# Reordering and halving the last row tile's output work (down projection, residual add, store) and shifting the attention-output normalisation steps

A Trainium2 kernel in raw Bass, reviewed for correctness before it was run.

## The reference

~~~python
import numpy as np
import jax
import jax.numpy as jnp
def _softmax(x, axis=-1):
    return jax.nn.softmax(x, axis=axis)
def _gelu(x):
    return jax.nn.gelu(x, approximate=True)
def _silu(x):
    return jax.nn.silu(x)
def _sigmoid(x):
    return jax.nn.sigmoid(x)
def _layernorm(x, axis=-1, eps=1e-05):
    m = jnp.mean(x, axis=axis, keepdims=True)
    v = jnp.var(x, axis=axis, keepdims=True)
    return (x - m) / jnp.sqrt(v + eps)
def _scatter_add(tgt, idx, src, axis=0):
    return tgt.at[idx].add(src)
def _segment_sum(src, seg, n):
    return jax.ops.segment_sum(src, seg, n)
kernel_name = 'mk_prb_d1_jaxref_r8_1b20d5'
def setup_inputs(seed: int=0):
    np.random.seed(seed)
    _w = jnp.asarray
    def _L0_attn_setup():
        import jax, jax.numpy as jnp
        import numpy as np
        HIDDEN = 512
        N_HEADS = 32
        N_KV_HEADS = 8
        HEAD_DIM = HIDDEN // N_HEADS
        N_REP = N_HEADS // N_KV_HEADS
        KV_DIM = N_KV_HEADS * HEAD_DIM
        def _kaiming_uniform(key, out_f, in_f):
            bound = 1.0 / np.sqrt(in_f)
            return jax.random.uniform(key, (out_f, in_f), jnp.float32, -bound, bound)
        def bitnet_linear(x, weight, scale_param):
            s = jnp.maximum(jnp.mean(jnp.abs(weight), axis=1), 1e-08)
            binary_w = jnp.sign(weight / s[:, None])
            y = jnp.einsum('bsi,oi->bso', x, binary_w)
            y = y * (s * scale_param)[None, None, :]
            return jnp.nan_to_num(y, nan=0.0, posinf=1000000.0, neginf=-1000000.0)
        key = jax.random.key(seed)
        ks = jax.random.split(key, 5)
        return {'hidden_states': jax.random.normal(ks[0], (1, 256, HIDDEN), jnp.float32), 'q_weight': _kaiming_uniform(ks[1], HIDDEN, HIDDEN), 'q_scale': jnp.ones((HIDDEN,), jnp.float32), 'k_weight': _kaiming_uniform(ks[2], KV_DIM, HIDDEN), 'k_scale': jnp.ones((KV_DIM,), jnp.float32), 'v_weight': _kaiming_uniform(ks[3], KV_DIM, HIDDEN), 'v_scale': jnp.ones((KV_DIM,), jnp.float32), 'o_weight': _kaiming_uniform(ks[4], HIDDEN, HIDDEN), 'o_scale': jnp.ones((HIDDEN,), jnp.float32)}
    _L0_attn_in = _L0_attn_setup()
    def _L0_ffn_setup():
        import jax, jax.numpy as jnp
        import numpy as np
        H, FF = (512, 1792)
        B, S = (4, 256)
        key = jax.random.key(seed)
        ks = jax.random.split(key, 7)
        x = jax.random.normal(ks[0], (B, S, H), dtype=jnp.float32)
        gate_t = jax.random.randint(ks[1], (FF, H), -1, 2, dtype=jnp.int32)
        up_t = jax.random.randint(ks[2], (FF, H), -1, 2, dtype=jnp.int32)
        down_t = jax.random.randint(ks[3], (H, FF), -1, 2, dtype=jnp.int32)
        gate_s = jax.random.uniform(ks[4], (FF,), jnp.float32, 0.01, 0.1)
        up_s = jax.random.uniform(ks[5], (FF,), jnp.float32, 0.01, 0.1)
        down_s = jax.random.uniform(ks[6], (H,), jnp.float32, 0.01, 0.1)
        return {'x': x, 'gate_t': gate_t, 'up_t': up_t, 'down_t': down_t, 'gate_s': gate_s, 'up_s': up_s, 'down_s': down_s}
    _L0_ffn_in = _L0_ffn_setup()
    _d = {'L0_attn_hidden_states': _L0_attn_in['hidden_states'], 'L0_attn_q_weight': _L0_attn_in['q_weight'], 'L0_attn_q_scale': _L0_attn_in['q_scale'], 'L0_attn_k_weight': _L0_attn_in['k_weight'], 'L0_attn_k_scale': _L0_attn_in['k_scale'], 'L0_attn_v_weight': _L0_attn_in['v_weight'], 'L0_attn_v_scale': _L0_attn_in['v_scale'], 'L0_attn_o_weight': _L0_attn_in['o_weight'], 'L0_attn_o_scale': _L0_attn_in['o_scale'], 'L0_ffn_gate_t': _L0_ffn_in['gate_t'], 'L0_ffn_up_t': _L0_ffn_in['up_t'], 'L0_ffn_down_t': _L0_ffn_in['down_t'], 'L0_ffn_gate_s': _L0_ffn_in['gate_s'], 'L0_ffn_up_s': _L0_ffn_in['up_s'], 'L0_ffn_down_s': _L0_ffn_in['down_s']}
    _x0 = _d['L0_attn_hidden_states']
    _d['L0_attn_hidden_states'] = jax.random.normal(jax.random.fold_in(jax.random.key(seed), 1), (1, 1024, 512), dtype=_x0.dtype)
    del _x0
    return _d
def reference(L0_attn_hidden_states, L0_attn_q_weight, L0_attn_q_scale, L0_attn_k_weight, L0_attn_k_scale, L0_attn_v_weight, L0_attn_v_scale, L0_attn_o_weight, L0_attn_o_scale, L0_ffn_gate_t, L0_ffn_up_t, L0_ffn_down_t, L0_ffn_gate_s, L0_ffn_up_s, L0_ffn_down_s):
    def _L0_attn_ref(hidden_states, q_weight, q_scale, k_weight, k_scale, v_weight, v_scale, o_weight, o_scale):
        import jax, jax.numpy as jnp
        import numpy as np
        HIDDEN = 512
        N_HEADS = 32
        N_KV_HEADS = 8
        HEAD_DIM = HIDDEN // N_HEADS
        N_REP = N_HEADS // N_KV_HEADS
        KV_DIM = N_KV_HEADS * HEAD_DIM
        def _kaiming_uniform(key, out_f, in_f):
            bound = 1.0 / np.sqrt(in_f)
            return jax.random.uniform(key, (out_f, in_f), jnp.float32, -bound, bound)
        def bitnet_linear(x, weight, scale_param):
            s = jnp.maximum(jnp.mean(jnp.abs(weight), axis=1), 1e-08)
            binary_w = jnp.sign(weight / s[:, None])
            y = jnp.einsum('bsi,oi->bso', x, binary_w)
            y = y * (s * scale_param)[None, None, :]
            return jnp.nan_to_num(y, nan=0.0, posinf=1000000.0, neginf=-1000000.0)
        b, s, _ = hidden_states.shape
        q = bitnet_linear(hidden_states, q_weight, q_scale)
        k = bitnet_linear(hidden_states, k_weight, k_scale)
        v = bitnet_linear(hidden_states, v_weight, v_scale)
        q = q.reshape(b, s, N_HEADS, HEAD_DIM).transpose(0, 2, 1, 3)
        k = k.reshape(b, s, N_KV_HEADS, HEAD_DIM).transpose(0, 2, 1, 3)
        v = v.reshape(b, s, N_KV_HEADS, HEAD_DIM).transpose(0, 2, 1, 3)
        k = jnp.repeat(k, N_REP, axis=1)
        v = jnp.repeat(v, N_REP, axis=1)
        scores = jnp.einsum('bhqd,bhkd->bhqk', q, k) / np.sqrt(HEAD_DIM)
        attn = jax.nn.softmax(scores, axis=-1)
        out = jnp.einsum('bhqk,bhkd->bhqd', attn, v)
        out = out.transpose(0, 2, 1, 3).reshape(b, s, HIDDEN)
        return bitnet_linear(out, o_weight, o_scale)
    def _L0_ffn_ref(x, gate_t, up_t, down_t, gate_s, up_s, down_s):
        import jax, jax.numpy as jnp
        import numpy as np
        H, FF = (512, 1792)
        B, S = (4, 256)
        Bb, Ss, Hh = x.shape
        x_flat = x.reshape(Bb * Ss, Hh)
        gate_w = gate_t.astype(jnp.float32) * gate_s[:, None]
        up_w = up_t.astype(jnp.float32) * up_s[:, None]
        down_w = down_t.astype(jnp.float32) * down_s[:, None]
        gate_out = x_flat @ gate_w.T
        up_out = x_flat @ up_w.T
        hidden = jax.nn.silu(gate_out) * up_out
        out_flat = hidden @ down_w.T
        return out_flat.reshape(Bb, Ss, -1)
    x = L0_attn_hidden_states
    xn = _layernorm(x, axis=-1)
    x = x + _L0_attn_ref(xn, L0_attn_q_weight, L0_attn_q_scale, L0_attn_k_weight, L0_attn_k_scale, L0_attn_v_weight, L0_attn_v_scale, L0_attn_o_weight, L0_attn_o_scale) + _L0_ffn_ref(xn, L0_ffn_gate_t, L0_ffn_up_t, L0_ffn_down_t, L0_ffn_gate_s, L0_ffn_up_s, L0_ffn_down_s)
    return x
_drawn_inputs = setup_inputs
def setup_inputs(seed=0):
    import zlib
    import numpy as np
    out = dict(_drawn_inputs(seed))
    spreads = {'L0_attn_q_scale': (1.0, 0.6),
     'L0_attn_k_scale': (1.0, 0.6),
     'L0_attn_v_scale': (1.0, 0.6),
     'L0_attn_o_scale': (1.0, 0.6)}
    factors = {'L0_attn_q_weight': 8.0,
     'L0_attn_k_weight': 8.0,
     'L0_attn_v_weight': 8.0,
     'L0_attn_o_weight': 8.0}
    for name, (base, spread) in spreads.items():
        noise = np.random.default_rng([zlib.crc32(name.encode()), seed]).standard_normal(out[name].shape)
        drawn = base * np.exp(spread * noise) if base else spread * noise
        out[name] = jnp.asarray(drawn.astype(out[name].dtype))
    for name, factor in factors.items():
        out[name] = (out[name] * factor).astype(out[name].dtype)
    return out
~~~

## The kernel before

This version passed the check below.

Parts that the change does not touch are left out, as marked.

~~~python
from contextlib import ExitStack
import concourse.bass as bass
from concourse import mybir
F32 = mybir.dt.float32
F16 = mybir.dt.float16
I32 = mybir.dt.int32
U8 = mybir.dt.uint8
ALU = mybir.AluOpType
ACT = mybir.ActivationFunctionType
AX = mybir.AxisListType
RMAX = bass.bass_isa.ReduceOp.max
P = 128
D = 16
EPS = 1e-5
SMALL = 1e-8
HUGE = 1e6
VTOP = 16384.0
TINY = 1e-30
EXPONENT = 0x7F800000
POW_MIN, POW_MAX = 2.0 ** -126, 2.0 ** 126
Q_GAIN = 16.0
LIFT = 16384.0
def layer_kernel(nc, x, wq, wk, wv, wo, sq, sk, sv, so, gate, up, down, sg, su, sd, out,
                 q_scratch, k_scratch, o_scratch, r_scratch):
    T, H = x.shape
    HC = H // P
    TT = T // P
    HALF = T // 2
    NH, NKV = wq.shape[1] // D, wk.shape[1] // D
    KV = NKV * D
    REP = NH // NKV
    FT = gate.shape[0]
    QT = NH * D // P
    HPT = P // D
    TERMS = 3
    KROWS = TERMS * D
    SROWS = KROWS + 2
    HI = P // 2
    LN = TT // 2
    UNITS = REP * HALF // P
    NQKV = (NH + 2 * NKV) * D
    SCALE = float(D) ** -0.5
    NG = NKV
    NP = NG // 2
    STEPS = 2 * TT
    FU = 2 * FT
    assert KV == P and HC * P == H and QT * P == NH * D and TT % 4 == 0
    K_, V_ = "k", "v"
    PROJ = [K_, 0, V_] + list(range(1, QT))
    pe_order = ("F0 S0 P0 Z0 P1 Z1 P2 Z2 P3 F1 F2 S1 F3 P4 F4 P5 F5 F6 F7 F8 F9 A0 F10 A1 F11 A2 A3 F12 "
                "A4 A5 F13 A6 A7 F14 A8 A9 F15 A10 A11 F16 A12 A13 F17 A14 A15 F18 T0 A16 F19 A17 A18 F20 "
                "A19 A20 F21 A21 A22 F22 A23 A24 F23 A25 A26 F24 A27 A28 F25 A29 A30 F26 A31 F27 ")
    dve_order = ("S0 Z0 F0 g0 Z1 G0 Z2 X0 Z3 g1 G1 F1 E2 X1 F2 S1 g2 F3 G2 F4 V2 g3 F5 G3 F6 X3 g4 F7 G4 "
                 "F8 X4 g5 F9 G5 F10 A0 X5 A1 F11 A2 A3 F12 A4 A5 F13 A6 A7 F14 A8 A9 F15 A10 A11 F16 A12 "
                 "A13 F17 A14 A15 F18 A16 F19 A17 A18 F20 A19 A20 F21 A21 A22 F22 A23 A24 F23 A25 A26 "
                 "F24 A27 A28 F25 A29 A30 F26 A31 F27 ")
    act_order = ("F0 E0 W0 E1 X0 F1 X1 F2 E3 F3 F4 V2 E4 F5 F6 X3 E5 F7 F8 X4 F9 F10 X5 F11 F12 F13 F14 "
                 "F15 F16 F17 F18 T0 F19 F20 F21 F22 F23 F24 F25 F26 F27 ")
    def steps_of(order):
        return [(step[0], int(step[1:])) for step in order.split()]
    pe_order, dve_order, act_order = steps_of(pe_order), steps_of(dve_order), steps_of(act_order)
    T_AT = [n for kind, n in pe_order[:pe_order.index(("T", 0))] if kind == "F"][-1]
    assert T_AT % 2 == 0 and len(PROJ) == 6
    assert pe_order.index(("T", 0)) > pe_order.index(("A", UNITS - 1))
    for order in (pe_order, dve_order):
        assert [n for kind, n in order if kind == "F"] == list(range(FU))
        assert [n for kind, n in order if kind == "A"] == list(range(2 * UNITS))
    assert [n for kind, n in act_order if kind == "F"] == list(range(FU))
    VY = PROJ.index(V_) % 2
    V_AT = [n for kind, n in dve_order[:dve_order.index(("V", PROJ.index(V_)))] if kind == "F"][-2]
    WF_BUFS = 4
    NORM = [(t, 0, T) for t in range(QT - 1)] + [(QT - 1, 0, HALF), (QT - 1, HALF, HALF)]
    NU = len(NORM)
    O_INVERT, O_NORM, O_SPLIT = [15, 19, 23, 27], [17, 21, 25, 29], [18, 22, 26, 30]
    FILL = 4
    FILLS = [(i, f, part) for i in range(FILL) for f in range(FT) for part in range(2)]
    D_OUT = [20, 24, 28]
    tail = "O0 C0 O1 C1 O2 C2 O3 D4 D5 O4 O5 D6 O6 D7 O7"
    tail = [(step[0], int(step[1:])) for step in tail.split()]
    T_STEP = 1
    BLOCK = TT * REP
    ROUND = [0, 2, 1, 3]
    def key_tile(r, j):
        return (j + (TT // 2) * (r >= REP // 2)) % TT
    def entry(j, i):
        e = j * REP + i
        e += j > T_STEP
        return e
    def score_bank(e):
        return 4 + e % 3
    T_ENTRY = (T_STEP + 1) * REP
    assert (BLOCK + 1) % 3 == 0
    def exps_before(e):
        return e - 2 if e - 3 < T_ENTRY else max(e - 3, T_ENTRY)
    def at(gp, s):
        gp = gp + s // (2 * STEPS)
        s = s % (2 * STEPS)
        return gp, s // STEPS, s % STEPS // TT, s % TT
    with ExitStack() as ctx:
        def sb(name, shape, dt):
            return ctx.enter_context(nc.sbuf_tensor(name, shape, dt))
        def sem(name):
            return ctx.enter_context(nc.semaphore(name))
        ps = ctx.enter_context(nc.psum_tensor("ps", [P, 8, 512], F32))
        def bank_pair(r):
            return ps[:, 2 * r:2 * r + 2, :].rearrange("p b n -> p (b n)")
        ident = sb("ident", [P, P], F32)
        ones = sb("ones", [P, P], F32)
# ... lines 109 to 290 left out
        def _(sp):
# ... lines 292 to 301 left out
            def load_shift(v, par, hf):
                sp.wait_ge(shift_ready, v + 1)
                for low in (0, HI):
                    for part in range(2):
                        row = low + KROWS + part
                        dst = qst[row:row + 1, par, hf].rearrange("p h n -> p (h n)")
                        sp.dma_start(dst, shp[:, hf, part, :]).then_inc(shift_loaded[par][hf], 16)
            def load_weights(w_, c0, loaded):
                sp.dma_start(wt[:, :, c0:c0 + w_.shape[1]], w_.rearrange("(c p) o -> p c o", p=P)).then_inc(loaded, 16)
            sp.sem_inc(rows_free, 2)
            sp.sem_inc(scores_free, 3)
# ... lines 313 to 316 left out
            for i in range(TT):
                sp.dma_start(xin[:, i, :], x_v[i]).then_inc(x_loaded[i], 16)
            load_weights(wk, NH * D, wk_loaded)
            load_weights(wq, 0, wq_loaded)
            load_weights(wv, NH * D + KV, wv_loaded)
            sp.dma_start(wot[:, :, :], wo.rearrange("(c p) o -> p c o", p=P)).then_inc(wo_loaded, 16)
            splits = 0
            for what in PROJ:
                if what == V_:
                    continue
                splits += 1
                sp.wait_ge(split_done, splits)
                if what == K_:
                    for term, part in enumerate([0, 0, 1]):
                        sp.dma_start(k_scratch[:, term], parts[:, 0, part, :]).then_inc(parts_stored[0], 16)
                    sp.wait_ge(parts_stored[0], 16 * TERMS)
                    sp.wait_ge(kones_ready, 2)
                    for par in range(2):
                        load_keys(kA, kA_loaded, par, par)
                        load_keys(kB, kB_loaded, par, par)
                else:
                    for term, part in enumerate([0, 1, 0]):
                        sp.dma_start(q_scratch[what * HPT:(what + 1) * HPT, term],
                                     parts[:, (splits - 1) % 2, part, :]).then_inc(parts_stored[(splits - 1) % 2], 16)
                    if what == 0:
                        sp.wait_ge(mag_ready, 2)
                        sp.wait_ge(parts_stored[1], 16 * TERMS)
                        for g in range(2):
                            for hf in range(2):
                                load_queries(g, g, hf)
            sp.wait_ge(parts_stored[0], 16 * TERMS * ((QT + 2) // 2))
            sp.wait_ge(parts_stored[1], 16 * TERMS * ((QT + 1) // 2))
            load_shift(0, 0, 0)
            def half_ended(gp, s, last):
                _, par, hf, _ = at(gp, s - 1)
                v = gp * 4 + s // TT - 1
                g = gp * 2 + par
                if not last:
                    sp.wait_ge(scores_ready, (v + 1) * REP * TT)
                    load_queries(g + 2, par, hf)
                    if hf == 0:
                        sp.wait_ge(rows_ready, (g + 1) * 2 * UNITS)
                        load_keys(kA, kA_loaded, g + 2, par)
                    else:
                        load_keys(kB, kB_loaded, g + 2, par)
                if not last or par == 0:
                    load_shift(v + 2, 1 - par, hf)
                sp.wait_ge(pv_free, v + 3)
                sp.dma_start(o_scratch[bass.ds(g * (REP * 2 * D), REP * 2 * D), hf * HALF:(hf + 1) * HALF],
                             osb[:, hf, :]).then_inc(osb_free[hf], 16)
            load_shift(1, 0, 1)
            for gp in range(NP - 1):
                for s in range(TT, 2 * STEPS + 1, TT):
                    half_ended(gp, s, False)
            for s in range(TT, 2 * STEPS + 1, TT):
                half_ended(NP - 1, s, True)
                if s >= STEPS + TT:
                    normalize_io(sp, QT - 1 + (s - STEPS - TT) // TT)
            for kind, i in tail:
                if kind == "O":
                    sp.wait_ge(out_ready, i + 1)
                    sp.dma_start(out.rearrange("(i p) h -> i p h", p=P)[i], ffn[i]).then_inc(out_stored, 16)
            sp.wait_ge(out_stored, 16 * TT)
        @block.gpsimd
        def _(pool):
            def add_residual(i):
                pool.wait_ge(ff_ready, i + 1)
                pool.wait_ge(res_loaded[i % 3], 16 * (i // 3 + 1))
                nc.gpsimd.tensor_tensor(ffn[i], ffn[i], res[:, i % 3, :], ALU.add).then_inc(res_added, 1)
            def load_ffn(f):
                pool.dma_start(wf[:, f % WF_BUFS, 0, :], gate[f]).then_inc(wf_loaded[f % WF_BUFS], 16)
                pool.dma_start(wf[:, f % WF_BUFS, 1, :], up[f]).then_inc(wf_loaded[f % WF_BUFS], 16)
            nc.gpsimd.memset(ident[:, :], 0.0).then_inc(pool_step, 1)
            pool.wait_ge(pool_step, 1)
            nc.gpsimd.affine_select(out=ident[:, :], in_=ident[:, :], compare_op=ALU.not_equal, fill=1.0, base=0,
                                    pattern=[[-1, P]], channel_multiplier=1).then_inc(consts_ready, 1)
            nc.gpsimd.memset(ones[:, :], 1.0).then_inc(consts_ready, 1)
            load_ffn(0)
            nc.gpsimd.memset(pick[:, :, :], 0.0).then_inc(pool_step, 1)
            nc.gpsimd.memset(own[:, :], 1.0).then_inc(pool_step, 1)
            pool.wait_ge(pool_step, 3)
            nc.gpsimd.affine_select(out=pick[:, :, :], in_=pick[:, :, :], compare_op=ALU.not_equal, fill=1.0, base=0,
                                    pattern=[[-D, 2 * QT], [0, REP], [-1, D]],
                                    channel_multiplier=1).then_inc(pick_ready, 1)
            nc.gpsimd.affine_select(out=own[:, :], in_=own[:, :], compare_op=ALU.is_ge, fill=0.0, base=0,
                                    pattern=[[-D, HPT]], channel_multiplier=1).then_inc(pool_step, 1)
            pool.wait_ge(pool_step, 4)
            nc.gpsimd.affine_select(out=own[:, :], in_=own[:, :], compare_op=ALU.is_ge, fill=0.0, base=D - 1,
                                    pattern=[[D, HPT]], channel_multiplier=-1).then_inc(pick_ready, 1)
            nc.gpsimd.memset(vext[:, :, :, :], 1.0).then_inc(consts_ready, 1)
            def magnitudes(sums, part):
                pool.wait_ge(abs_ready, part + 1)
                n = HC * sums.shape[-1] // 4
                of = absolute[:, 0:HC * n].rearrange("p (c n) -> p c n", c=HC)
                nc.gpsimd.tensor_tensor(of[:, 0:2, :], of[:, 0:2, :], of[:, 2:4, :], ALU.add).then_inc(mag_step, 1)
                pool.wait_ge(mag_step, part + 1)
                nc.gpsimd.tensor_tensor(sums, of[:, 0, :], of[:, 1, :], ALU.add).then_inc(mag_ready, 1)
            pool.wait_ge(x_loaded[TT - 1], 16)
            for f in range(1, WF_BUFS):
                load_ffn(f)
            magnitudes(mags, 0)
            pool.wait_ge(gain_ready, 1)
            nc.gpsimd.partition_all_reduce(gain[:, 1:2], gain[:, 0:1], P, RMAX).then_inc(gmax_ready, 1)
            def hidden_low(w):
                f, hf = w // 2, w % 2
                pool.wait_ge(hhi_ready, w + 1)
                nc.gpsimd.tensor_tensor(hlo[:, f, hf * HALF:(hf + 1) * HALF], hb[:, w % 2, :],
                                        hhi[:, f, hf * HALF:(hf + 1) * HALF], ALU.subtract).then_inc(hlo_ready, 1)
            magnitudes(omags, 1)
            def split_max(v, hf):
                pool.wait_ge(max_taken, v + 1)
                nc.gpsimd.tensor_tensor(shp[:, hf, 0, :], mxs[:, :], ones[0:UNITS, :], ALU.mult).then_inc(shift_step, 1)
                pool.wait_ge(shift_step, v + 1)
                nc.gpsimd.tensor_tensor(shp[:, hf, 1, :], mxs[:, :], shp[:, hf, 0, :], ALU.subtract).then_inc(shift_ready, 1)
            for w in range(FU):
                f, hf = w // 2, w % 2
                if w == T_AT + 1:
                    split_max(0, 0)
                if hf == 0 and 1 <= f <= FT - WF_BUFS:
                    pool.wait_ge(up_ready, w)
                    load_ffn(f + WF_BUFS - 1)
                if w == V_AT:
                    pool.wait_ge(vmax_ready, 1)
                    nc.gpsimd.partition_all_reduce(vg[:, 1:2], vg[:, 0:1], P, RMAX).then_inc(vred_ready, 1)
                if w == FU - 1:
                    pool.wait_ge(vext_ready, 1)
                    nc.gpsimd.tensor_copy(vcur[:, 0, :, :], vext[:, :, 0, :]).then_inc(vcur_ready, 1)
                hidden_low(w)
            pool.dma_start(wd[:, :, :], down.rearrange("(f p) h -> p f h", p=P)).then_inc(wd_loaded, 16)
            def next_values(g, par):
                pool.wait_ge(probs_free, 2 + STEPS * g)
                nc.gpsimd.tensor_copy(vcur[:, 1 - par, :, :],
                                      vext[:, :, bass.ds(g + 1, 1), :].rearrange("p k g d -> p k (g d)")).then_inc(vcur_ready, 1)
# ... lines 450 to 461 left out
            for i in range(TT):
                if i >= 3:
                    pool.wait_ge(res_added, i - 2)
                pool.dma_start(res[:, i % 3, :], x_v[i]).then_inc(res_loaded[i % 3], 16)
                if i >= 2:
                    add_residual(i - 2)
# ... lines 468 to 470 left out
        def _(act):
# ... lines 472 to 482 left out
            def absolute_weights():
# ... lines 484 to 486 left out
                act.wait_ge(wv_loaded, 16)
                nc.scalar.activation(of, wt, ACT.Abs).then_inc(abs_ready, 1)
            for b in range(TT // LN):
                act.wait_ge(stats_ready, LN * (b + 1))
# ... lines 491 to 498 left out
            act.dma_start(sob[:, :], so.to_broadcast([P, H])).then_inc(sob_loaded, 16)
            act.dma_start(dsb[:, :], sd.to_broadcast([P, H])).then_inc(dsb_loaded, 16)
            def hidden_high(n):
                f, hf = n // 2, n % 2
                act.wait_ge(h_ready, n + 1)
                nc.scalar.copy(hhi[:, f, hf * HALF:(hf + 1) * HALF], hb[:, n % 2, :]).then_inc(hhi_ready, 1)
            def take_max(v, bank):
                act.wait_ge(maxT_ready, v + 1)
# ... lines 507 to 509 left out
            for kind, n in act_order:
# ... lines 511 to 533 left out
                elif kind == "X":
                    splits += 1
                    act.wait_ge(guarded, 2 * n + 2)
                    act.wait_ge(out_factors_ready, 1 if PROJ[n] == K_ else 2)
                    if splits > 2:
                        act.wait_ge(parts_stored[(splits - 1) % 2], 16 * TERMS * ((splits - 1) // 2))
# ... lines 540 to 602 left out
        def _(dve):
# ... lines 604 to 682 left out
            for kind, n in dve_order:
# ... lines 684 to 728 left out
                elif kind == "S":
# ... lines 730 to 733 left out
                    dve.wait_ge(dsb_loaded, 16)
                    nc.vector.tensor_scalar(dsb[:, :], dsb[:, :], gain[:, 2:3], None, ALU.mult).then_inc(dsb_ready, 1)
                elif kind == "g":
                    dve.wait_ge(y_ready, n + 1)
# ... lines 738 to 756 left out
                elif kind == "F":
# ... lines 758 to 762 left out
                    nc.vector.scalar_tensor_tensor(out=hb[:, n % 2, :], in0=ps[:, 5 + 2 * (n % 2), :],
                                                   scalar=usc[:, f:f + 1], in1=gt[:, n % 2, :],
                                                   op0=ALU.mult, op1=ALU.mult).then_inc(h_ready, 1)
                elif kind == "V":
                    dve.wait_ge(vred_ready, 1)
                    step(nc.vector.tensor_scalar(vg[:, 2:3], vg[:, 1:2], TINY, 1.0 / VTOP, ALU.max, ALU.mult))
                    nc.vector.reciprocal(vg[:, 3:4], vg[:, 2:3]).then_inc(vscale_ready, 1)
                    nc.vector.tensor_scalar(sob[:, :], sob[:, :], vg[:, 2:3], None, ALU.mult).then_inc(vscale_ready, 1)
                elif kind == "A":
                    row_max(n, n // UNITS, n % UNITS)
            def step_rows(gp, s, last):
# ... lines 774 to 780 left out
                dve.wait_ge(sums_loaded[u], 16)
                n = NORM[u][2] // D
                nc.vector.reciprocal(rsum[:, u, 0:n], rsum[:, u, 0:n]).then_inc(rsum_ready, 1)
            def normalize_output(u):
                t, c0, n = NORM[u]
                dve.wait_ge(num_loaded[u], 16)
                dve.wait_ge(rec_loaded[u], 16)
                nc.vector.tensor_tensor(y[:, t % 2, c0:c0 + n], y[:, t % 2, c0:c0 + n], ga[:, c0:c0 + n],
                                        ALU.mult).then_inc(normed, 1)
            def o_low(u):
                t, c0, n = NORM[u]
                dve.wait_ge(o_hi, u + 1)
                nc.vector.tensor_tensor(oparts[:, t, 1, c0:c0 + n], y[:, t % 2, c0:c0 + n], oparts[:, t, 0, c0:c0 + n],
                                        ALU.subtract).then_inc(o_split, 1)
            def down_out(i):
                dve.wait_ge(down_ready, i + 1)
                nc.vector.tensor_tensor(ffn[i], ps[:, i, :], dsb[:, :], ALU.mult).then_inc(ff_ready, 1)
            def rows_out(i):
                dve.wait_ge(oproj_ready, i + 1)
                if i >= 2:
                    dve.wait_ge(out_ready, i - 1)
                nc.vector.tensor_tensor(att[:, i % 2, :], ps[:, i % FILL, :], sob[:, :], ALU.mult).then_inc(att_ready, 1)
                dve.wait_ge(att_ready, 2 * i + 1)
                guard(att[:, i % 2, :], H).then_inc(att_ready, 1)
                dve.wait_ge(att_ready, 2 * i + 2)
                dve.wait_ge(res_added, i + 1)
                nc.vector.tensor_tensor(ffn[i], ffn[i], att[:, i % 2, :], ALU.add).then_inc(out_ready, 1)
            step_rows(0, 0, False)
            for gp in range(NP - 1):
                for s in range(1, 2 * STEPS + 1):
                    step_rows(gp, s, False)
            for s in range(1, 2 * STEPS):
                step_rows(NP - 1, s, True)
                if s in O_INVERT:
                    invert(O_INVERT.index(s))
                if s in O_NORM:
                    normalize_output(O_NORM.index(s))
                if s in O_SPLIT:
                    o_low(O_SPLIT.index(s))
                if s in D_OUT:
                    down_out(D_OUT.index(s))
            down_out(FILL - 1)
            for kind, i in tail:
                if kind == "C":
                    (invert, normalize_output, o_low)[i](NU - 1)
                elif kind == "D":
                    down_out(i)
                else:
                    rows_out(i)
        @block.tensor
        def _(pe):
            pe.wait_ge(consts_ready, 1)
            for i in range(TT):
                pe.wait_ge(xn_ready, i + 1)
                if i >= 4:
                    pe.wait_ge(xlo_ready, i - 3)
                for c in range(HC):
                    mm = nc.tensor.transpose(ps[:, i % 4, c * P:(c + 1) * P], xn[:, i % 4, c * P:(c + 1) * P], ident[:, :])
                mm.then_inc(xT_ready, 1)
            def sum_magnitudes(part):
                pe.wait_ge(mag_ready, part + 1)
                if part == 0:
                    pe.wait_ge(consts_ready, 2)
                    for col in range(QT + 1):
                        nc.tensor.matmul(ps[:, 7, col:col + 1], mags[:, col * P:(col + 1) * P], ones[:, 0:1],
                                         start=True, stop=True)
                    mm = nc.tensor.matmul(ps[:, 7, KV:2 * KV], ones[:, :], mags[:, NH * D + KV:NQKV], start=True, stop=True)
                else:
                    pe.wait_ge(y_ready, 3)
                    mm = nc.tensor.matmul(ps[:, 0, :], ones[:, :], omags, start=True, stop=True)
                mm.then_inc(sums_ready, 1)
            def head_factors(stage):
                if stage == 0:
                    pe.wait_ge(pick_ready, 1)
                    pe.wait_ge(power_ready, 1)
                    for t in range(QT):
                        mm = nc.tensor.matmul(ps[:, 7, 2 * KV + t:2 * KV + t + 1], pick[:, t, :], power[:, QT:QT + 1],
                                              start=True, stop=True)
                    mm.then_inc(both_ready, 1)
                elif stage == 1:
                    pe.wait_ge(product_ready, 1)
                    nc.tensor.transpose(ps[0:QT, 7, 3 * KV:4 * KV], both[:, :], ident[:, :]).then_inc(productT_ready, 1)
                elif stage == 2:
                    pe.wait_ge(diag_ready, 1)
                    nc.tensor.matmul(ps[:, 7, 2 * KV + QT:2 * KV + QT + NH], ones[0:QT, :],
                                     head_diag[:, :, :].rearrange("q t h -> q (t h)"), start=True,
                                     stop=True).then_inc(spread_ready, 1)
            def project(n):
                what = PROJ[n]
                pe.wait_ge(sign_ready, 1 if n == 0 else 2)
                pe.wait_ge(xlo_ready, TT)
                if n >= 2:
# ... lines 873 to 882 left out
                else:
                    c0 = NH * D if what == K_ else what * P
                    for hf in range(2):
                        for c in range(HC):
                            for xs in (xhi, xlo):
                                mm = nc.tensor.matmul(ps[:, 2 * (n % 2) + hf, :], sgn[:, c, c0:c0 + P],
                                                      xs[:, c, hf * HALF:(hf + 1) * HALF],
                                                      start=(c == 0 and xs is xhi), stop=(c == HC - 1 and xs is xlo))
                mm.then_inc(proj_ready, 1)
            def feed_forward(w):
                f, hf = w // 2, w % 2
                pe.wait_ge(wf_loaded[f % WF_BUFS], 32 * (f // WF_BUFS + 1))
                pe.wait_ge(xlo_ready, LN if w == 0 else TT)
                if w == 1:
                    pe.wait_ge(factors_ready, 2)
# ... lines 898 to 902 left out
                for z, ready in ((0, gate_ready), (1, up_ready)):
                    for c in range(HC):
                        for xs in (xhi, xlo):
                            mm = nc.tensor.matmul(ps[:, 4 + 2 * (w % 2) + z, :], wf[:, f % WF_BUFS, z, c * P:(c + 1) * P],
                                                  xs[:, c, hf * HALF:(hf + 1) * HALF],
                                                  start=(c == 0 and xs is xhi), stop=(c == HC - 1 and xs is xlo))
                    mm.then_inc(ready, 1)
            def half_rows(par, hf, idx, b):
                head, qt = idx // (HALF // P), idx % (HALF // P)
                low = b * HI
                return nc.tensor.matmul(ps[:, 2 * (idx % 2) + b, :],
                                        qst[low:low + KROWS, par, hf, head, qt * P:(qt + 1) * P],
                                        kA[low:low + KROWS, par, :], start=True, stop=True)
            def rows(n, par, hf, idx):
                pe.wait_ge(rows_free, n + 1)
                half_rows(par, hf, idx, 0)
                half_rows(par, hf, idx, 1).then_inc(rows_ready, 1)
            def transpose_max(v, hf, bank):
                pe.wait_ge(rows_free, 2 + (v + 1) * UNITS)
                nc.tensor.transpose(ps[0:UNITS, bank, 0:P], nmx[:, hf, :], ident[:, :]).then_inc(maxT_ready, 1)
            for kind, n in pe_order:
                if kind == "P":
                    project(n)
                elif kind == "S":
                    sum_magnitudes(n)
                elif kind == "Z":
                    head_factors(n)
                elif kind == "F":
                    feed_forward(n)
                elif kind == "A":
                    if n == 0:
                        pe.wait_ge(y_ready, len(PROJ))
                        pe.wait_ge(kA_loaded[0], 32)
                    if n % UNITS == 0:
                        pe.wait_ge(q_loaded[0][n // UNITS], 32)
                    rows(n, 0, n // UNITS, n % UNITS)
                elif kind == "T":
                    pe.wait_ge(h_ready, T_AT)
                    transpose_max(0, 0, 6)
            def down_proj(i, f, part):
                if f == 0 and part == 0:
                    if i < 4:
                        pe.wait_ge(wd_loaded, 16)
                        pe.wait_ge(rows_free, 2 + NG * 2 * UNITS)
                    elif i < 7:
                        pe.wait_ge(scores_free, 3 + NG * STEPS * REP)
                    else:
                        pe.wait_ge(pv_free, 2 + 2 * NG)
                mm = nc.tensor.matmul(ps[:, i, :], (hhi, hlo)[part][:, f, i * P:(i + 1) * P], wd[:, f, :],
                                      start=(f == 0 and part == 0), stop=(f == FT - 1 and part == 1))
                if f == FT - 1 and part == 1:
                    mm.then_inc(down_ready, 1)
            def scores(gp, s, last, opening=False):
                gp_, par, hf, j = at(gp, s)
                block_ = gp * 4 + s // TT
                if j == 0:
                    pe.wait_ge(q_loaded[par][hf], 32 * (gp_ + 1))
                    pe.wait_ge(shift_loaded[par][hf], 64 * (gp_ + 1))
                    if hf == 0:
                        pe.wait_ge(kB_loaded[par], 32 * (gp_ + 1))
                with_rows = not (last and par == 1)
                if with_rows and j == 0:
                    pe.wait_ge(q_loaded[1 - par][hf], 32 * (gp_ + par + 1))
                    if hf == 0:
                        pe.wait_ge(kA_loaded[1 - par], 32 * (gp_ + par + 1))
                if not with_rows:
                    fill = list(range(len(FILLS) * (s - STEPS) // STEPS, len(FILLS) * (s - STEPS + 1) // STEPS))
                transposes = not (last and s >= STEPS + TT)
                for i, r in enumerate(ROUND):
                    kt = key_tile(r, j)
                    half = kt // (TT // 2)
                    low = half * HI
                    e = entry(j, i)
# ... lines 976 to 978 left out
                    if opening and i == 2:
                        pe.wait_ge(h_ready, FU)
                    nc.tensor.matmul(ps[:, score_bank(e), :],
                                     kB[low:low + SROWS, par, kt % (TT // 2) * P:(kt % (TT // 2) + 1) * P],
                                     qst[low:low + SROWS, par, hf, r, :], start=True, stop=True).then_inc(scores_ready, 1)
                    idx = 2 * j + i // 2
                    if with_rows and i < REP - 1:
                        if i % 2 == 0:
                            pe.wait_ge(rows_free, (gp_ * 2 + par + 1) * (2 * UNITS) + hf * UNITS + idx + 1)
                        mm = half_rows(1 - par, hf, idx, 1 - half)
                        if i % 2 == 1:
                            mm.then_inc(rows_ready, 1)
                        if i == REP - 2:
                            half_rows(1 - par, hf, idx, half).then_inc(rows_ready, 1)
# ... lines 993 to 999 left out
                if j == T_STEP and transposes:
                    pe.wait_ge(scores_free, block_ * BLOCK + exps_before(T_ENTRY) + 3)
                    transpose_max(block_ + 1, 1 - hf, score_bank(T_ENTRY))
            def times_values(gp, s, part, cut):
                gp_, par, hf, j = at(gp, s)
                step_ = gp * (2 * STEPS) + s
                if part == 0:
                    if j == 0:
                        pe.wait_ge(pv_free, gp * 4 + s // TT + 2)
                        if hf == 0:
                            pe.wait_ge(vcur_ready, gp * 2 + par + 1)
                    pe.wait_ge(scores_free, 3 + (step_ + 1) * REP)
                of = slice(part * (HALF // cut), (part + 1) * (HALF // cut))
                for r in range(REP):
                    mm = nc.tensor.matmul(ps[32 * r:32 * r + 32, 7, of], vcur[:, par, key_tile(r, j), :],
                                          probs[:, s % 2, r, of], start=(j == 0 and part == 0),
                                          stop=(j == TT - 1 and part == cut - 1))
                if part == cut - 1:
                    mm.then_inc(probs_free, 1)
            pe.wait_ge(h_ready, FU - 1)
            pe.wait_ge(kones_ready, 2)
            scores(0, 0, False, opening=True)
            for gp in range(NP - 1):
                for s in range(2 * STEPS):
                    scores(gp, s + 1, False)
            for s in range(2 * STEPS - 1):
                scores(NP - 1, s + 1, True)
            times_values(NP - 1, 2 * STEPS - 1, 0, 1)
            def out_proj(i):
                pe.wait_ge(sign_ready, 3)
                pe.wait_ge(o_split, NU if i >= TT // 2 else NU - 1)
                if i < FILL:
                    pe.wait_ge(ff_ready, i + 1)
                else:
                    pe.wait_ge(att_ready, 2 * (i - FILL) + 1)
                for t in range(QT):
                    for part in range(2):
                        mm = nc.tensor.matmul(ps[:, i % FILL, :], oparts[:, t, part, i * P:(i + 1) * P], sgno[:, t, :],
                                              start=(t == 0 and part == 0), stop=(t == QT - 1 and part == 1))
                mm.then_inc(oproj_ready, 1)
            for kind, i in tail:
                if kind == "O":
                    out_proj(i)
                elif kind == "D":
                    for f in range(FT):
                        for part in range(2):
                            down_proj(i, f, part)
_INS = ["x", "wq", "wk", "wv", "wo", "sq", "sk", "sv", "so", "gate", "up", "down", "sg", "su", "sd"]
def kernel(L0_attn_hidden_states, L0_attn_q_weight, L0_attn_q_scale, L0_attn_k_weight, L0_attn_k_scale,
           L0_attn_v_weight, L0_attn_v_scale, L0_attn_o_weight, L0_attn_o_scale, L0_ffn_gate_t, L0_ffn_up_t,
           L0_ffn_down_t, L0_ffn_gate_s, L0_ffn_up_s, L0_ffn_down_s):
    import numpy as np
    import concourse.bacc as bacc
    from concourse.bass_utils import run_bass_kernel_spmd
    _, T, H = L0_attn_hidden_states.shape
    FT = L0_ffn_gate_t.shape[0] // P
    def columns(v):
        return np.ascontiguousarray(np.asarray(v).reshape(-1, P).T)
    def tiles(w):
        w = np.asarray(w).reshape(FT, P, H // P, P)
        return np.ascontiguousarray(w.transpose(0, 3, 2, 1)).reshape(FT, P, H)
    def turned(w):
        return np.ascontiguousarray(np.asarray(w).T)
    def row(v):
        return np.ascontiguousarray(np.asarray(v).reshape(1, -1))
    arrays = {
        "x": np.ascontiguousarray(np.asarray(L0_attn_hidden_states).reshape(T, H)),
        "wq": turned(L0_attn_q_weight), "wk": turned(L0_attn_k_weight),
        "wv": turned(L0_attn_v_weight), "wo": turned(L0_attn_o_weight),
        "sq": columns(L0_attn_q_scale), "sk": columns(L0_attn_k_scale),
        "sv": row(L0_attn_v_scale), "so": row(L0_attn_o_scale),
# ... lines 1071 to 1073 left out
    NH = arrays["wq"].shape[1] // D
    NKV = arrays["wk"].shape[1] // D
    nc = bacc.Bacc("TRN2", target_bir_lowering=False, num_devices=1)
    args = [nc.dram_tensor(n, arrays[n].shape, mybir.dt.from_np(arrays[n].dtype), kind="ExternalInput").ap() for n in _INS]
    args.append(nc.dram_tensor("out", (T, H), F32, kind="ExternalOutput").ap())
    args.append(nc.dram_tensor("q_scratch", (NH, 3, D, T), F16, kind="Internal").ap())
    args.append(nc.dram_tensor("k_scratch", (NKV, 3, D, T), F16, kind="Internal").ap())
    args.append(nc.dram_tensor("o_scratch", (NH * 2 * D, T), F32, kind="Internal").ap())
    args.append(nc.dram_tensor("r_scratch", (NH, T), F32, kind="Internal").ap())
# ... lines 1083 to 1086 left out
~~~

## The change

The change shortens the tail of the layer. The last output projection now runs before the last down projection, and that down projection is computed in two column halves, so the scaling, final add and store of the first half overlap the matmuls of the second. For this tile the residual is folded into the attention rows on GpSimd ahead of time, which leaves one multiply and one add per half after the matmuls. Two of the interleaved normalisation steps also move one step later, to give their loads more time to arrive.

~~~diff
--- before.py
+++ after.py
@@ -70,13 +70,15 @@
     V_AT = [n for kind, n in dve_order[:dve_order.index(("V", PROJ.index(V_)))] if kind == "F"][-2]
     WF_BUFS = 4
     NORM = [(t, 0, T) for t in range(QT - 1)] + [(QT - 1, 0, HALF), (QT - 1, HALF, HALF)]
     NU = len(NORM)
-    O_INVERT, O_NORM, O_SPLIT = [15, 19, 23, 27], [17, 21, 25, 29], [18, 22, 26, 30]
+    O_INVERT, O_NORM, O_SPLIT = [15, 19, 23, 27], [18, 22, 26, 30], [19, 23, 27, 31]
     FILL = 4
     FILLS = [(i, f, part) for i in range(FILL) for f in range(FT) for part in range(2)]
     D_OUT = [20, 24, 28]
-    tail = "O0 C0 O1 C1 O2 C2 O3 D4 D5 O4 O5 D6 O6 D7 O7"
+    tail = "O0 C0 O1 C1 O2 C2 O3 D4 D5 O4 O5 D6 O6 O7 D7"
+    assert tail.split()[-2:] == [f"O{TT - 1}", f"D{TT - 1}"]
+    LAST_PARTS = [slice(z * H // 2, (z + 1) * H // 2) for z in range(2)]
     tail = [(step[0], int(step[1:])) for step in tail.split()]
     T_STEP = 1
     BLOCK = TT * REP
     ROUND = [0, 2, 1, 3]
@@ -372,18 +374,26 @@
                 half_ended(NP - 1, s, True)
                 if s >= STEPS + TT:
                     normalize_io(sp, QT - 1 + (s - STEPS - TT) // TT)
             for kind, i in tail:
-                if kind == "O":
+                if kind == "O" and i < TT - 1:
                     sp.wait_ge(out_ready, i + 1)
                     sp.dma_start(out.rearrange("(i p) h -> i p h", p=P)[i], ffn[i]).then_inc(out_stored, 16)
-            sp.wait_ge(out_stored, 16 * TT)
+            for z, of in enumerate(LAST_PARTS):
+                sp.wait_ge(out_ready, TT + z)
+                sp.dma_start(out.rearrange("(i p) h -> i p h", p=P)[TT - 1][:, of], ffn[TT - 1][:, of]).then_inc(out_stored, 16)
+            sp.wait_ge(out_stored, 16 * (TT - 1 + len(LAST_PARTS)))
         @block.gpsimd
         def _(pool):
             def add_residual(i):
-                pool.wait_ge(ff_ready, i + 1)
+                to = ffn[i]
+                if i == TT - 1:
+                    to = att[:, i % 2, :]
+                    pool.wait_ge(att_ready, 2 * i + 2)
+                else:
+                    pool.wait_ge(ff_ready, i + 1)
                 pool.wait_ge(res_loaded[i % 3], 16 * (i // 3 + 1))
-                nc.gpsimd.tensor_tensor(ffn[i], ffn[i], res[:, i % 3, :], ALU.add).then_inc(res_added, 1)
+                nc.gpsimd.tensor_tensor(to, to, res[:, i % 3, :], ALU.add).then_inc(res_added, 1)
             def load_ffn(f):
                 pool.dma_start(wf[:, f % WF_BUFS, 0, :], gate[f]).then_inc(wf_loaded[f % WF_BUFS], 16)
                 pool.dma_start(wf[:, f % WF_BUFS, 1, :], up[f]).then_inc(wf_loaded[f % WF_BUFS], 16)
             nc.gpsimd.memset(ident[:, :], 0.0).then_inc(pool_step, 1)
@@ -801,11 +811,20 @@
                     dve.wait_ge(out_ready, i - 1)
                 nc.vector.tensor_tensor(att[:, i % 2, :], ps[:, i % FILL, :], sob[:, :], ALU.mult).then_inc(att_ready, 1)
                 dve.wait_ge(att_ready, 2 * i + 1)
                 guard(att[:, i % 2, :], H).then_inc(att_ready, 1)
+                if i == TT - 1:
+                    return
                 dve.wait_ge(att_ready, 2 * i + 2)
                 dve.wait_ge(res_added, i + 1)
                 nc.vector.tensor_tensor(ffn[i], ffn[i], att[:, i % 2, :], ALU.add).then_inc(out_ready, 1)
+            def last_out(z):
+                i, of = TT - 1, LAST_PARTS[z]
+                dve.wait_ge(down_ready, TT + z)
+                nc.vector.tensor_tensor(ffn[i][:, of], ps[:, i, of], dsb[:, of], ALU.mult).then_inc(ff_ready, 1)
+                dve.wait_ge(res_added, TT)
+                dve.wait_ge(ff_ready, TT + z)
+                nc.vector.tensor_tensor(ffn[i][:, of], ffn[i][:, of], att[:, i % 2, of], ALU.add).then_inc(out_ready, 1)
             step_rows(0, 0, False)
             for gp in range(NP - 1):
                 for s in range(1, 2 * STEPS + 1):
                     step_rows(gp, s, False)
@@ -822,8 +841,11 @@
             down_out(FILL - 1)
             for kind, i in tail:
                 if kind == "C":
                     (invert, normalize_output, o_low)[i](NU - 1)
+                elif kind == "D" and i == TT - 1:
+                    for z in range(len(LAST_PARTS)):
+                        last_out(z)
                 elif kind == "D":
                     down_out(i)
                 else:
                     rows_out(i)
@@ -938,18 +960,18 @@
                     rows(n, 0, n // UNITS, n % UNITS)
                 elif kind == "T":
                     pe.wait_ge(h_ready, T_AT)
                     transpose_max(0, 0, 6)
-            def down_proj(i, f, part):
-                if f == 0 and part == 0:
+            def down_proj(i, f, part, of=slice(0, H)):
+                if f == 0 and part == 0 and of.start == 0:
                     if i < 4:
                         pe.wait_ge(wd_loaded, 16)
                         pe.wait_ge(rows_free, 2 + NG * 2 * UNITS)
                     elif i < 7:
                         pe.wait_ge(scores_free, 3 + NG * STEPS * REP)
                     else:
                         pe.wait_ge(pv_free, 2 + 2 * NG)
-                mm = nc.tensor.matmul(ps[:, i, :], (hhi, hlo)[part][:, f, i * P:(i + 1) * P], wd[:, f, :],
+                mm = nc.tensor.matmul(ps[:, i, of], (hhi, hlo)[part][:, f, i * P:(i + 1) * P], wd[:, f, of],
                                       start=(f == 0 and part == 0), stop=(f == FT - 1 and part == 1))
                 if f == FT - 1 and part == 1:
                     mm.then_inc(down_ready, 1)
             def scores(gp, s, last, opening=False):
@@ -1040,11 +1062,12 @@
             for kind, i in tail:
                 if kind == "O":
                     out_proj(i)
                 elif kind == "D":
-                    for f in range(FT):
-                        for part in range(2):
-                            down_proj(i, f, part)
+                    for of in (LAST_PARTS if i == TT - 1 else [slice(0, H)]):
+                        for f in range(FT):
+                            for part in range(2):
+                                down_proj(i, f, part, of)
 _INS = ["x", "wq", "wk", "wv", "wo", "sq", "sk", "sv", "so", "gate", "up", "down", "sg", "su", "sd"]
 def kernel(L0_attn_hidden_states, L0_attn_q_weight, L0_attn_q_scale, L0_attn_k_weight, L0_attn_k_scale,
            L0_attn_v_weight, L0_attn_v_scale, L0_attn_o_weight, L0_attn_o_scale, L0_ffn_gate_t, L0_ffn_up_t,
            L0_ffn_down_t, L0_ffn_gate_s, L0_ffn_up_s, L0_ffn_down_s):
~~~

## The check

The check is the build for the chip, then a run in the instruction-level simulator with its race detector on. The run must end, and the outputs must be finite and agree with the reference within bounds. The ways it can end:

A. it passes
B. a data race: two accesses to the same memory (SBUF, PSUM or DRAM) that nothing orders, a PSUM bank conflict among them
C. a semaphore race: a wait that different increments can meet, or an increment or clear that is not ordered with a wait and can change what the wait sees
D. deadlock or hang: instructions wait on each other for ever, whether the build finds the cycle, the simulator stops, or the run times out
E. NaN or inf turns up in an output or on the way
F. wrong values: finite, but they differ from the reference by more than the check allows
G. a read of memory that was never written or still holds another tile's data, or an access out of bounds
H. the build refuses the kernel: no space, an operand or instruction that the hardware rules do not allow, or a check of the builder such as low-precision accumulation
I. the chip stops the program with an error

## The review, before the run

Sizes: T=1024, H=512, TT=8, FT=14, NG=8, STEPS=16, NU=5, FILL=4. `LAST_PARTS` is 0:256 and 256:512.

**PSUM bank 7, the riskiest place.** `down_proj(7, f, part, of)` writes `ps[:, i, of]` with i=7. Both halves are in the same 2 KiB bank, on all 128 partitions.
- The last matmul of half 0 takes `down_ready` from 7 to 8. PE then goes straight on to 28 matmuls into columns 256:512 of bank 7, with no wait, because the guard `of.start == 0` skips it.
- DVE `last_out(0)` waits `down_ready, TT + z`, which is 8, and reads `ps[:, 7, 0:256]`.
- Nothing orders that read against the half-1 matmuls. `down_ready` orders it only after half 0, and PE waits on nothing from DVE before half 1.
- The bytes are disjoint, but bank and quadrants are the same. The Trainium skill's PSUM page says a TensorE write and a VectorE access to one bank and quadrant at the same time collide, disjoint columns included.
- DVE may be held a little by `res_added`, but only after this read. Its earlier work, `rows_out(7)`, needs only O7, which PE finished before D7. DVE is therefore likely to be waiting when half 0 ends, so the overlap is the intended schedule.

Elsewhere the visible code hands PSUM over by whole bank. Gate and up have separate banks and separate ready counts, `out_proj` waits `ff_ready` or `att_ready` before reusing a bank, and `T0` waits `h_ready, T_AT` before taking bank 6. This is the first visible handover of half a bank while PE still writes the other half. A free bank for half 1 would avoid it.

**Accumulation flags.** Each half opens with `start=True`. The second start clears bank 7's written-bits but not the finished data of half 0. `sum_magnitudes(0)` already puts several `start=True` matmuls in one bank and passed, so the values should hold.

**Semaphore counts.**
- `down_ready`: 7 + 2 = 9; waits of 8 and 9. Met.
- `ff_ready`: 7 from `down_out`, then 8 and 9. `last_out` waits `TT + z` before adding in place. Met.
- `att_ready`: two per tile, 16 after the guard of tile 7. Pool waits `2 * i + 2` = 16. O7 needs 7, which `rows_out(3)` supplies.
- `res_added`: 8 after Pool's last add; `last_out` waits 8.
- `out_ready`: 7 + 2; SP waits 8, then 9.
- `out_stored`: 7 + 2 DMAs, 144, equal to `16 * (TT - 1 + len(LAST_PARTS))`.
- `res_loaded[1]`: tiles 1, 4 and 7, so 48; Pool waits 48.

**Deadlock.** `rows_out(7)` returns before waiting for `res_added`, so Pool's new wait on `att_ready` closes no cycle. Pool's earlier adds need `ff_ready` up to 7, and D6 precedes O6 on DVE.

**SBUF.** `att[:, 1, :]` was last read by `rows_out(5)`, covered by the wait `out_ready, i - 1` = 6. Pool's in-place add comes after the guard, and DVE reads it after `res_added`. The SP store of `ffn[7][:, 0:256]` runs beside DVE writes to columns 256:512, which are different bytes. The two stores to `out` are disjoint.

**Shifted steps.** The DVE loop runs s=1..31, so 31 in `O_SPLIT` is reached. Each unit still goes invert, normalise, split in order. The hidden ACT code must produce `o_hi` 4 by then; if its loop stopped at 30, DVE would hang. A loop over 32 steps is the natural reading.

**Numerics and build.** Only the order in which three fp32 terms are added changes. Slices are legal, the tail assertion holds, and N=256 fits a bank.

Least trusted: the pair `dve.wait_ge(down_ready, TT + z)` and the unguarded second pass of `for of in (LAST_PARTS ...)`, which touch bank 7 together. The remaining doubt is whether the race detector judges PSUM by bank or by byte.

Chances: A 0.32, B 0.58, C 0.02, D 0.03, E 0.01, F 0.01, G 0.01, H 0.01, I 0.01

Forecast: B

## The result

The version failed with a data race.

~~~text
PsumBankConflict: PSUM bank conflict (core 0): DVE READ(ps) and the earlier PE WRITE(ps) both use PSUM bank 7, partitions 0-31, and nothing orders them: the earlier instruction is PE instruction #2949 and engine DVE is only synchronized with PE instructions through #2921. Two engines may not access one 2048-byte PSUM bank within the same 32-partition quadrant at the same time, reads included and whether or not their bytes overlap (here partitions 0-127 on PE and 0-127 on DVE): the bank is one single-ported RAM per partition and the hardware does not arbitrate. On trn2 the NEFF runs to completion and NRT reports TRAINIUM_NC_ERROR_TYPE_PSUM_COLLISION (NRT_EXEC_COMPLETED_WITH_ERR, code 1004), a colliding read can return corrupted data and a colliding Activation or DVE write is mostly dropped; measured for every pairing of a PE write, an Activation read or write and a DVE read or write in one block, clean across quadrants and across banks. Order the two with a semaphore wait, or put them on different banks. (neuron-cc's scheduler fences such pairs, in a pass concourse does not run; Tile serializes the accesses to each PSUM bank.)
Prior Instruction I-7311 :  PE Matmult out=[dt.float32@ps_set+3840:[[4096, 128], [1, 256]]] in=[dt.float16@wd_set+6912:[[7168, 128], [1, 256]], dt.float16@hlo_set+14208:[[14336, 128], [1, 128]]] start_tensor_calc=False stop_tensor_calc=True tile_size=(128, 128) tile_position=(0, 0)  update:S[down_ready]++1
Current Instruction I-3158 : DVE TensorTensor wait:S[down_ready]>=8 out=[dt.float32@wf_set+512:[[2048, 128], [1, 256]]] in=[dt.float32@ps_set+3584:[[4096, 128], [1, 256]], dt.float32@dsb_set:[[512, 128], [1, 256]]] op=AluOpType.mult  update:S[ff_ready]++1
~~~

## The repair

A later version passed the same check. Against the failing version:

~~~diff
--- before.py
+++ after.py
@@ -72,18 +72,19 @@
     NORM = [(t, 0, T) for t in range(QT - 1)] + [(QT - 1, 0, HALF), (QT - 1, HALF, HALF)]
     NU = len(NORM)
     O_INVERT, O_NORM, O_SPLIT = [15, 19, 23, 27], [18, 22, 26, 30], [19, 23, 27, 31]
     FILL = 4
     FILLS = [(i, f, part) for i in range(FILL) for f in range(FT) for part in range(2)]
     D_OUT = [20, 24, 28]
     tail = "O0 C0 O1 C1 O2 C2 O3 D4 D5 O4 O5 D6 O6 O7 D7"
     assert tail.split()[-2:] == [f"O{TT - 1}", f"D{TT - 1}"]
     LAST_PARTS = [slice(z * H // 2, (z + 1) * H // 2) for z in range(2)]
+    LAST_BANK = FILL
     tail = [(step[0], int(step[1:])) for step in tail.split()]
     T_STEP = 1
     BLOCK = TT * REP
     ROUND = [0, 2, 1, 3]
     def key_tile(r, j):
         return (j + (TT // 2) * (r >= REP // 2)) % TT
     def entry(j, i):
         e = j * REP + i
         e += j > T_STEP
@@ -814,19 +815,19 @@
                 guard(att[:, i % 2, :], H).then_inc(att_ready, 1)
                 if i == TT - 1:
                     return
                 dve.wait_ge(att_ready, 2 * i + 2)
                 dve.wait_ge(res_added, i + 1)
                 nc.vector.tensor_tensor(ffn[i], ffn[i], att[:, i % 2, :], ALU.add).then_inc(out_ready, 1)
             def last_out(z):
                 i, of = TT - 1, LAST_PARTS[z]
                 dve.wait_ge(down_ready, TT + z)
-                nc.vector.tensor_tensor(ffn[i][:, of], ps[:, i, of], dsb[:, of], ALU.mult).then_inc(ff_ready, 1)
+                nc.vector.tensor_tensor(ffn[i][:, of], ps[:, i if z == 0 else LAST_BANK, of], dsb[:, of], ALU.mult).then_inc(ff_ready, 1)
                 dve.wait_ge(res_added, TT)
                 dve.wait_ge(ff_ready, TT + z)
                 nc.vector.tensor_tensor(ffn[i][:, of], ffn[i][:, of], att[:, i % 2, of], ALU.add).then_inc(out_ready, 1)
             step_rows(0, 0, False)
             for gp in range(NP - 1):
                 for s in range(1, 2 * STEPS + 1):
                     step_rows(gp, s, False)
             for s in range(1, 2 * STEPS):
                 step_rows(NP - 1, s, True)
@@ -956,27 +957,30 @@
                         pe.wait_ge(y_ready, len(PROJ))
                         pe.wait_ge(kA_loaded[0], 32)
                     if n % UNITS == 0:
                         pe.wait_ge(q_loaded[0][n // UNITS], 32)
                     rows(n, 0, n // UNITS, n % UNITS)
                 elif kind == "T":
                     pe.wait_ge(h_ready, T_AT)
                     transpose_max(0, 0, 6)
             def down_proj(i, f, part, of=slice(0, H)):
-                if f == 0 and part == 0 and of.start == 0:
-                    if i < 4:
+                bank = i if of.start == 0 else LAST_BANK
+                if f == 0 and part == 0:
+                    if bank != i:
+                        pe.wait_ge(ff_ready, LAST_BANK + 1)
+                    elif i < 4:
                         pe.wait_ge(wd_loaded, 16)
                         pe.wait_ge(rows_free, 2 + NG * 2 * UNITS)
                     elif i < 7:
                         pe.wait_ge(scores_free, 3 + NG * STEPS * REP)
                     else:
                         pe.wait_ge(pv_free, 2 + 2 * NG)
-                mm = nc.tensor.matmul(ps[:, i, of], (hhi, hlo)[part][:, f, i * P:(i + 1) * P], wd[:, f, of],
+                mm = nc.tensor.matmul(ps[:, bank, of], (hhi, hlo)[part][:, f, i * P:(i + 1) * P], wd[:, f, of],
                                       start=(f == 0 and part == 0), stop=(f == FT - 1 and part == 1))
                 if f == FT - 1 and part == 1:
                     mm.then_inc(down_ready, 1)
             def scores(gp, s, last, opening=False):
                 gp_, par, hf, j = at(gp, s)
                 block_ = gp * 4 + s // TT
                 if j == 0:
                     pe.wait_ge(q_loaded[par][hf], 32 * (gp_ + 1))
                     pe.wait_ge(shift_loaded[par][hf], 64 * (gp_ + 1))
~~~

## Which parts matter

Each of these was run through the same check:

- only the part of the repair at lines 81 to 81 (from `tail = [(step[0], int(step[1:])) for step in tail.split()]`) of the failing version: failed with a data race, as before
- the repair without its part at lines 823 to 823 (from `nc.vector.tensor_tensor(ffn[i][:, of], ps[:, i, of], dsb[:, of], ALU.m`) of the failing version: gave wrong values ("output 0 (1, 1024, 512): relative error 5.595e-02 (under 2e-2 is asked for); farthest at (0, 999, 426): -34.408668518066406 for 29.617340087890625")
- the repair without its part at lines 973 to 973 (from `mm = nc.tensor.matmul(ps[:, i, of], (hhi, hlo)[part][:, f, i * P:(i + `) of the failing version: failed with a data race, as before

## Why

The fault is bank 7 being shared by PE and DVE while the last down projection runs in two halves. PE runs `for of in (LAST_PARTS if i == TT - 1 else [slice(0, H)]):`, and each pass issues 14 × 2 = 28 matmuls into `ps[:, i, of]` with i = 7. Half 0 writes columns 0:256 of bank 7 and half 1 writes columns 256:512 of the same bank.

The last matmul of half 0 takes `down_ready` from 7 to 8. PE then enters half 1 without a wait, because the guard `of.start == 0` skips every wait there. On DVE, `last_out(0)` passes `dve.wait_ge(down_ready, TT + z)` at 8 and reads `ps[:, i, of]` in bank 7. That wait orders the read after half 0. Nothing orders it against half 1 in either direction.

The message gives exactly these numbers:
- The DVE instruction waits `S[down_ready]>=8` and reads at `ps_set+3584`, which is 7 × 512, column 0 of bank 7.
- The PE instruction writes at `ps_set+3840`, which is column 256 of bank 7.
- Its operands `wd_set+6912` (13 × 512 + 256) and `hlo_set+14208` (13 × 1024 + 7 × 128) make it f = 13, part 1, row tile 7: the last matmul of half 1.
- DVE is synchronized through #2921 and the matmul is #2949. The gap of 28 is one half, so #2921 is the end of half 0.

The columns are disjoint, but the checker judges by bank and 32-partition quadrant. The second read, `last_out(1)`, waits for 9 and follows all of PE's writes, so it was not at fault.

The repair sends half 1 to bank 4 (`LAST_BANK = FILL`). Two lines carry this, and the partial runs confirm both:
- The matmul line, now writing `ps[:, bank, of]`. Without it, half 1 stays in bank 7 and the run failed with a data race, as before.
- The DVE line, now reading `LAST_BANK` for z = 1. Without it, DVE reads columns 256:512 of bank 7, which the last down projection no longer writes. The run gave wrong values, farthest at (0, 999, 426): row 999 lies in tile 7 and column 426 in the second half. By the visible code those columns last held attention sums from `times_values`.

The constant alone changed nothing, as its run shows.

The new `pe.wait_ge(ff_ready, LAST_BANK + 1)` waits for 5, which means `down_out(4)` has read bank 4. `out_proj` uses only banks 0 to 3, so that is bank 4's last earlier use. Without the wait, the visible code would not order half 1 after that read. The furthest point on DVE that PE's other visible waits reach is `att_ready` 7, for O7. `rows_out(3)` supplies it, and that precedes `down_out(4)` on DVE. Leaving this wait out was not run.

This cures the fault and does not merely silence the check: while DVE reads bank 7, PE writes a different bank. The moved `O_NORM` and `O_SPLIT` steps, the order of O7 and D7, Pool's residual add into `att` and the split store all stay in the passing version, so none of them needed repair.

The evidence does not settle how far the two engines would overlap in time. The matmul named as earlier is the last of half 1, so DVE may have reached its read late.

## On a chip

It can do harm when the DVE read overlaps half 1's matmuls in time: the read can return corrupted data, and a collision that is raised ends the run with status 1004. This rests on the tool message and on the Trainium skill's page "PSUM — Partial Sum Buffer", which reports such collisions measured on trn2 even at disjoint columns of one bank. No chip run of this kernel is shown.

## The review in hindsight

The forecast was right, and so was the cause. The deciding step was placing `dve.wait_ge(down_ready, TT + z)` at 8 beside the unguarded second pass of `for of in (LAST_PARTS ...)`, then judging by bank and quadrant and not by column. The suggested way out, a free bank for half 1, is what the repair does.

One flaw is the timing argument. "DVE may be held a little by `res_added`, but only after this read" overlooks `rows_out(6)`. It comes earlier on DVE and waits `dve.wait_ge(res_added, i + 1)` at 7, so DVE can also be held before the read. The claim that DVE is likely waiting when half 0 ends was therefore unproved, and the message lists the last matmul of half 1 as the earlier instruction. The race did not need that claim: it rests on a missing order, whichever engine comes first.

The 0.32 left for a pass was generous. The rule the review itself cited already covers disjoint columns.

## What to carry to other kernels

When one matmul output is split into column parts so that a reader can start early, check whether the parts share a PSUM bank. Disjoint columns do not separate PE from DVE within one bank and quadrant, so the later part needs another bank or a wait on the reader. When a part moves to another bank, move writer and reader together: here one without the other gave the old race or wrong values. Find the new bank's earlier uses by other engines as well, and make the matmuls wait for them.
